# A change to a kernel

A Trainium2 kernel in raw Bass. Each change is traced through the code before it is run; then its result is given, and at the end why.

## The inputs

The reference program's inputs, by name, type and shape:

~~~text
x: float32 [16, 256, 256]
ctx_1024: float32 [16, 256, 256]
mask_1x1xSxS2_ik0: int32 [1, 1, 256, 256]
L0_xattn_Wq: float32 [256, 256]
L0_xattn_bq: float32 [256]
L0_xattn_Wk: float32 [256, 256]
L0_xattn_bk: float32 [256]
L0_xattn_Wv: float32 [256, 256]
L0_xattn_bv: float32 [256]
L0_xattn_Wo: float32 [256, 256]
L0_xattn_bo: float32 [256]
L0_ffn_W_r: float32 [256, 256]
L0_ffn_W_k: float32 [256, 256]
L0_ffn_W_v: float32 [256, 256]
L0_ffn_mu_r: float32 [256]
L0_ffn_mu_k: float32 [256]
L1_xattn_Wq: float32 [256, 256]
L1_xattn_bq: float32 [256]
L1_xattn_Wk: float32 [256, 256]
L1_xattn_bk: float32 [256]
L1_xattn_Wv: float32 [256, 256]
L1_xattn_bv: float32 [256]
L1_xattn_Wo: float32 [256, 256]
L1_xattn_bo: float32 [256]
L1_ffn_router_w: float32 [256, 8]
L1_ffn_router_b: float32 [8]
L1_ffn_W1: float32 [8, 256, 1024]
L1_ffn_b1: float32 [8, 1024]
L1_ffn_W2: float32 [8, 1024, 256]
L1_ffn_b2: float32 [8, 256]
~~~

## The kernel

This version passes the check below. Parts that the changes do not touch are left out, as marked.

~~~python
from contextlib import ExitStack
import numpy as np
import concourse.bass as bass
from concourse import mybir
F32 = mybir.dt.float32
BF16 = mybir.dt.bfloat16
F32R = mybir.dt.float32r
I32 = mybir.dt.int32
U32 = mybir.dt.uint32
ALU = mybir.AluOpType
ACT = mybir.ActivationFunctionType
AX = mybir.AxisListType
P = 128
B, S, D = 16, 256, 256
H = 16
DK = D // H
QT = S // P
NT = B * QT
KC = D // P
HC = P // DK
G = 4
E, FF = 8, 1024
FC = FF // P
R = 2 * P
RT = R // P
SLOT_TILES = (2 * B * S + E * (R - 1)) // R
# ... lines 27 to 33 left out
def keep_rows(dve, kit, tiles, upd, xnew, stats, aggr, x_ready, i):
    n = upd.shape[1]
    dve.tensor_tensor(xnew[:, :, :], kit.x[:, tiles, :], upd[:, :, :], ALU.add).then_inc(x_ready, 1)
    dve.wait_ge(x_ready, 3 * i + 1)
    for t in range(n):
        last = dve.bn_stats(stats[:, t, :], xnew[:, t, :])
    last.then_inc(x_ready, 1)
    dve.wait_ge(x_ready, 3 * i + 2)
    dve.tensor_scalar(kit.x[:, tiles, :], xnew[:, :, :], 1.0, None, ALU.mult)
    for t in range(n):
        last = dve.bn_aggr(aggr[:, t, :], stats[:, t, :])
    last.then_inc(x_ready, 1)
    dve.wait_ge(x_ready, 3 * i + 3)
    dve.tensor_scalar(kit.mv[:, tiles, :], aggr[:, :, :], 1.0, None, ALU.mult)
class Split:
    def __init__(self, nc, ctx, name, parts_d, part_of_pair, zero=None):
        def sb(n, shape, dt=BF16):
            return ctx.enter_context(nc.sbuf_tensor(f"{name}_{n}", shape, dt))
        def sem(n):
            return nc.alloc_semaphore(f"{name}_{n}")
        self.parts_d, self.part_of_pair = parts_d, part_of_pair
        if zero is not None:
            self.zero = zero
            self.whole = sb("whole", [P, KC, S], F32)
# ... lines 58 to 60 left out
        self.rest = sb("rest", [P, KC, S], F32)
        self.parts = sb("parts", [P, 2, 3, KC, S])
        self.stacked = sb("stacked", [PAIRS * DK, 2, H, S])
        self.parting, self.parted = sem("parting"), sem("parted")
        self.written, self.stacks = [sem("written0"), sem("written1")], [sem("stack0"), sem("stack1")]
    def take(self, act, b, ps, bias):
        if not isinstance(b, int) or b > 0:
            act.wait_ge(self.parted, b)
        for c in range(KC):
            last = act.activation(self.whole[:, c, :], ps[:, c, :], ACT.Identity, bias=bias[:, c:c + 1])
        last.then_inc(self.taken, 1)
    def split(self, eng, b, par):
        high, middle, low = (self.parts[:, par, j, :, :] for j in range(3))
        eng.wait_ge(self.taken, b + 1)
        if not isinstance(b, int) or b >= 2:
            eng.wait_ge(self.written[par], (b - par) * 8)
        eng.tensor_tensor(high, self.whole[:, :, :], self.zero[:, 0:1].unsqueeze(2).to_broadcast([P, KC, S]), ALU.add)\
# ... lines 78 to 83 left out
    def free_parts(self, eng, b, par):
        if not isinstance(b, int) or b >= 2:
# ... lines 86 to 98 left out
    def take_middle(self, act, b, par):
        act.wait_ge(self.rested, b + 1)
        act.activation(self.parts[:, par, 1, :, :], self.rest[:, :, :], ACT.Copy).then_inc(self.middles, 1)
# ... lines 102 to 105 left out
    def stack(self, sp, b, par):
# ... lines 107 to 110 left out
        rows = self.parts_d[par].rearrange("j (d h) t -> j d h t", h=H)
        i = 0
        for n in (3, 2, 1):
            j = self.part_of_pair[i]
            src = rows[j:j + 1, :, :, :].to_broadcast([n, DK, H, S]) if self.part_of_pair is K_PART else rows[j:j + n, :, :, :]
# ... lines 116 to 119 left out
def attend_keys(nc, kit, d):
    U = H // 2
    n4 = NT // 4
    PARTS = slice(0, n4), slice(n4, NT)
    with ExitStack() as ctx:
        def sb(name, shape, dt=F32):
            return ctx.enter_context(nc.sbuf_tensor("a_" + name, shape, dt))
        def sem(name):
            return nc.alloc_semaphore("a_" + name)
# ... lines 129 to 131 left out
        all_stats = sb("all_stats", [P, NT, 6])
        added = sb("added", [P, QT, D])
        mask_i = sb("mask_i", [P, QT, S], I32)
        mask_b = sb("mask_b", [P, QT, S], BF16)
        ident_b = sb("ident_b", [P, P], BF16)
        seen = sb("seen", [P, 3, QT])
        rstd = sb("rstd", [P, 2, NT])
        zeros = sb("zeros", [P, D])
        ctxT = sb("ctxT", [P, 2, KC, S])
        centred, xn = sb("centred", [P, QT, D]), sb("xn", [P, QT, D])
        xnT = sb("xnT", [P, KC, S])
# ... lines 143 to 145 left out
        pr = sb("pr", [P, 2, 4, S])
        prT = sb("prT", [P, 2, 2, QT, S])
        oT = sb("oT", [P, 2, H // G, S])
        rden = sb("rden", [P, QT, H])
        on = sb("on", [P, QT, D])
        onT = sb("onT", [P, KC, S])
# ... lines 152 to 154 left out
        ps_step = ctx.enter_context(nc.psum_tensor("a_ps_step", [P, 512], F32))
        ps_o = ctx.enter_context(nc.psum_tensor("a_ps_o", [P, 512], F32))
        ps_s = ctx.enter_context(nc.psum_tensor("a_ps_s", [P, 2, 2, QT, S], F32))
        ps_t = ctx.enter_context(nc.psum_tensor("a_ps_t", [P, 2, QT, S], F32))
        step4 = ps_step[:, :].rearrange("p (a b) -> p a b", a=2)
        w_in, misc_in, ident_in = sem("w_in"), sem("misc_in"), sem("ident_in")
# ... lines 161 to 166 left out
        centred_ready, xn_ready, xnT_ps, xnT_ready = sem("centred_ready"), sem("xn_ready"), sem("xnT_ps"), sem("xnT_ready")
# ... lines 168 to 174 left out
        y_ps, upd_ready, x_ready = sem("y_ps"), sem("upd_ready"), sem("x_ready")
        block = ctx.enter_context(nc.Block())
        def batches(eng, body):
            body(0, 0, True, False)
            with eng.Fori(1, B - 2, 2) as b:
                body(b, 1, False, False)
                body(b + 1, 0, False, False)
            body(B - 1, 1, False, True)
        @block.sync
        def _(sp):
            def load_x(i):
                sp.dma_start(kit.x[:, n4 * i:n4 * (i + 1), :],
                             d["x"][P * n4 * i:P * n4 * (i + 1), :].rearrange("(t p) c -> p t c", p=P)).then_inc(x_in[i], 16)
            load_x(0)
            for buf, w in ((wk, "wkT"), (wq, "wqT"), (wv, "wvT"), (wo, "woT")):
                sp.dma_start(buf[:, :, :], d[w].rearrange("(c p) n -> p c n", p=P)).then_inc(w_in, 16)
            def load(b, par):
                sp.dma_start(ctxT[:, par, :, :], d["ctxT"][:, bass.ds(b * S, S)].rearrange("(c p) n -> p c n", p=P))\
# ... lines 193 to 202 left out
            with sp.Fori(2, B - 1, 2) as b:
# ... lines 204 to 212 left out
        def _(act):
            act.dma_start(kit.ident[:, :], kit.ident_d).then_inc(ident_in, 16)
            act.dma_start(mask_i[:, :, :], d["mask"].rearrange("(t p) k -> p t k", p=P)).then_inc(misc_in, 16)
            for buf, n in ((bq, "bq"), (bk, "bk"), (bv, "bv")):
                act.dma_start(buf[:, :], d[n]).then_inc(misc_in, 16)
            for t in range(QT):
                act.dma_start(added[:, t, :], d["bo"]).then_inc(misc_in, 16)
# ... lines 220 to 223 left out
            act.wait_ge(misc_in, 16 * (4 + QT))
            def step_xnT(b):
                act.wait_ge(xnT_ps, b + 1)
                act.activation(xnT[:, :, :], step4, ACT.Copy).then_inc(xnT_ready, 1)
            def step_k(b):
                act.wait_ge(k_ps, b + 1)
                k.take(act, b, step4, bk)
            def step_q(b):
                act.wait_ge(q_ps, b + 1)
                q.take(act, b, step4, bq)
# ... lines 234 to 246 left out
            def body(b, par, first, last):
                for u in range(U):
# ... lines 249 to 256 left out
                    if u == 6 and not first:
                        act.wait_ge(onT_ps, b)
                        act.activation(onT[:, :, :], step4, ACT.Copy).then_inc(onT_ready, 1)
                    act.wait_ge(t_ps, 2 * (b * U + u) + 2)
                    act.activation(prT[:, u % 2, 1, :, :], ps_t[:, 1, :, :], ACT.Copy).then_inc(prT_act, 1)
            batches(act, body)
            act.wait_ge(onT_ps, B)
            act.activation(onT[:, :, :], step4, ACT.Copy).then_inc(onT_ready, 1)
        @block.gpsimd
        def _(pool):
# ... lines 267 to 269 left out
            def normalize(b):
                if not isinstance(b, int) or b > 0:
                    pool.wait_ge(xnT_ps, b)
                rows = bass.ds(QT * b, QT)
                pool.tensor_tensor(centred[:, :, :], kit.x[:, rows, :], kit.mv[:, rows, 0:1].to_broadcast([P, QT, D]),
                                   ALU.subtract).then_inc(centred_ready, 1)
                pool.wait_ge(centred_ready, b + 1)
                pool.tensor_tensor(xn[:, :, :], centred[:, :, :],
                                   rstd[:, 0, rows].unsqueeze(2).to_broadcast([P, QT, D]), ALU.mult).then_inc(xn_ready, 1)
# ... lines 279 to 286 left out
            with pool.Fori(2, B - 1, 2) as b:
# ... lines 288 to 292 left out
        def _(dve):
            def statistics(i):
                tiles = range(NT)[PARTS[i]]
                for t in tiles:
                    if t % n4 == 0:
                        dve.wait_ge(x_in[t // n4], 16)
# ... lines 299 to 307 left out
            dve.tensor_copy(ident_b[:, :], kit.ident[:, :]).then_inc(setup, 1)
            dve.wait_ge(sd_ready, 1)
            dve.reciprocal(rstd[:, 0, PARTS[0]], rstd[:, 1, PARTS[0]]).then_inc(setup, 1)
            dve.wait_ge(misc_in, 16 * (4 + QT))
# ... lines 312 to 330 left out
            def maxima(b, u, par):
                n = b * U + u
                if not isinstance(b, int) or n >= 2:
                    dve.wait_ge(pr_ready, 2 * (n - 1))
                for i in range(2):
                    rows = slice(QT * i, QT * (i + 1))
                    dve.wait_ge(s_ps, 2 * n + i + 1)
                    dve.tensor_reduce(mx[:, par, rows], ps_s[:, par, i, :, :], AX.X, ALU.max).then_inc(mx_ready, 1)
                    dve.wait_ge(mx_ready, 2 * n + i + 1)
                    dve.tensor_scalar(nmx[:, par, rows], mx[:, par, rows], -SCALE, None, ALU.mult).then_inc(nmx_ready, 1)
# ... lines 341 to 360 left out
            def body(b, par, first, last):
                for u in range(U):
# ... lines 363 to 377 left out
                    if u == 7 and not first:
                        keep_rows(dve, kit, bass.ds(QT * (b - 1), QT), upd, xnew, stats, aggr, x_ready, b - 1)
            def take_group(group, par):
                dve.tensor_copy(oT[:, par, group, :], ps_o[:, 0:S]).then_inc(oT_ready, 1)
            batches(dve, body)
            dve.wait_ge(o_ps, B * H // G)
            take_group(H // G - 1, 1)
            step_back(B - 1, 0)
            step_back(B - 1, 1)
            step_y(B - 1)
            keep_rows(dve, kit, bass.ds(QT * (B - 1), QT), upd, xnew, stats, aggr, x_ready, B - 1)
        @block.tensor
        def _(pe):
            pe.wait_ge(ident_in, 16)
            pe.wait_ge(w_in, 64)
# ... lines 393 to 396 left out
            def step_xnT(b):
                pe.wait_ge(xn_ready, b + 1)
                for c in range(KC):
                    for t in range(QT):
                        last = pe.transpose(step4[:, c, P * t:P * (t + 1)], xn[:, t, P * c:P * (c + 1)], kit.ident[:, :])
# ... lines 402 to 409 left out
            def step_q(b):
                pe.wait_ge(xnT_ready, b + 1)
                for m in range(KC):
                    last = product(step4[:, m, :], lambda c: wq[:, c, P * m:P * (m + 1)], lambda c: xnT[:, c, :], KC)
# ... lines 414 to 419 left out
            def step_back(b, par, half, bank_free):
                pe.wait_ge(*bank_free)
                pe.wait_ge(oT_ready, b * (H // G) + 2 * half + 2)
                for t in range(QT):
                    for i in range(2):
                        last = pe.transpose(ps_step[:, (2 * t + i) * P:(2 * t + i + 1) * P],
                                            oT[:, par, 2 * half + i, P * t:P * (t + 1)], kit.ident[:, :])
                last.then_inc(back_ps, 1)
            def step_onT(b, bank_free):
                pe.wait_ge(*bank_free)
                pe.wait_ge(on_ready, 2 * b + 2)
                for c in range(KC):
                    for t in range(QT):
                        last = pe.transpose(step4[:, c, P * t:P * (t + 1)], on[:, t, P * c:P * (c + 1)], kit.ident[:, :])
# ... lines 434 to 448 left out
            def turn(b, u, i):
                n = b * U + u
                pe.wait_ge(pr_ready, 2 * n + i + 1)
                if not isinstance(b, int) or n >= 1:
                    pe.wait_ge((prT_dve, prT_act)[i], n)
                for k in range(QT):
                    for t in range(QT):
                        last = pe.transpose(ps_t[:, i, k, P * t:P * (t + 1)],
                                            pr[:, u % 2, 2 * i + t, P * k:P * (k + 1)], kit.ident[:, :])
                last.then_inc(t_ps, 1)
            def values(b, u, par):
# ... lines 460 to 462 left out
                if u % 2 == 0 and (not isinstance(b, int) or n >= 2):
# ... lines 464 to 466 left out
                for k in range(QT):
                    for i in range(2):
                        h = 2 * u + i
                        j = 2 * DK * (h % G)
                        last = pe.matmul(ps_o[j:j + 2 * DK, 0:S], va[:, par, k, h, :], prT[:, u % 2, i, k, :],
# ... lines 472 to 484 left out
            def body(b, par, first, last):
                for u in range(U):
# ... lines 487 to 505 left out
                    for i in range(2):
                        turn(b, u, i)
# ... lines 508 to 518 left out
            values(B - 1, U - 1, 1)
            step_back(B - 1, 1, 0, (upd_ready, B))
            step_back(B - 1, 1, 1, (on_ready, 2 * B - 1))
            step_onT(B - 1, (on_ready, 2 * B))
            step_y(B - 1)
def channel_mix(nc, kit, d):
    with ExitStack() as ctx:
        def sb(name, shape, dt=F32):
            return ctx.enter_context(nc.sbuf_tensor("b_" + name, shape, dt))
        def sem(name):
            return nc.alloc_semaphore("b_" + name)
        def psum(name):
            return ctx.enter_context(nc.psum_tensor("b_" + name, [P, 2, S], F32))
        wr, wk, wv = (sb(n, [P, KC, D]) for n in ("wr", "wk", "wv"))
        mu, rest = sb("mu", [P, 2, KC]), sb("rest", [P, 2, KC])
        rstd = sb("rstd", [P, 2, NT])
        xn = sb("xn", [P, QT, D])
        xT = sb("xT", [P, KC, S + 1])
        part = sb("part", [P, 2, KC, S])
        mix = sb("mix", [P, 2, 2, KC, S])
        kk = sb("kk", [P, KC, S])
# ... lines 540 to 544 left out
        ps_x, ps_r, ps_k, ps_y = (psum(n) for n in ("ps_x", "ps_r", "ps_k", "ps_y"))
        w_in, mu_in = sem("w_in"), sem("mu_in")
        setup, sd_ready = sem("setup"), sem("sd_ready")
        xn_ready, x_ps, xT_ready, part_ready = sem("xn_ready"), sem("x_ps"), sem("xT_ready"), sem("part_ready")
        mixed = sem("mixed")
        k_ps, kk_ready, r_ps, gate_ready = sem("k_ps"), sem("kk_ready"), sem("r_ps"), sem("gate_ready")
        y_ps, upd_ready, x_ready = sem("y_ps"), sem("upd_ready"), sem("x_ready")
        block = ctx.enter_context(nc.Block())
        def batches(eng, body):
            body(0, 0, False)
            with eng.Fori(1, B - 2, 2) as b:
                body(b, 1, False)
                body(b + 1, 0, False)
            body(B - 1, 1, True)
        @block.sync
        def _(sp):
            for i, n in enumerate(("mu_r", "mu_k")):
                sp.dma_start(mu[:, i, :], d[n]).then_inc(mu_in, 16)
            for buf, w in ((wk, "wkT"), (wr, "wrT"), (wv, "wvT")):
                sp.dma_start(buf[:, :, :], d[w].rearrange("(c p) n -> p c n", p=P)).then_inc(w_in, 16)
# ... lines 565 to 572 left out
        def _(act):
# ... lines 574 to 576 left out
            def turned(b):
                act.wait_ge(x_ps, b + 1)
                if not isinstance(b, int) or b > 0:
                    act.wait_ge(mixed, b)
                act.activation(xT[:, :, 1:S + 1], ps_x[:, :, :], ACT.Copy).then_inc(xT_ready, 1)
                for i in range(2):
                    for c in range(KC):
                        last = act.activation(part[:, i, c, :], ps_x[:, c, :], ACT.Copy, scale=mu[:, i, c:c + 1])
                last.then_inc(part_ready, 1)
            def gates(b):
                act.wait_ge(r_ps, b + 1)
                if not isinstance(b, int) or b > 0:
# ... lines 589 to 597 left out
        def _(dve):
# ... lines 599 to 605 left out
            def normalize(b):
                if not isinstance(b, int) or b > 0:
                    dve.wait_ge(x_ps, b)
                for t in range(QT):
                    last = dve.tensor_scalar(xn[:, t, :], kit.x[:, QT * b + t, :], kit.mv[:, QT * b + t, 0:1],
                                             rstd[:, 0, bass.ds(QT * b + t, 1)], ALU.subtract, ALU.mult)
                last.then_inc(xn_ready, 1)
            def mixing(b, par):
                dve.wait_ge(xT_ready, b + 1)
                dve.wait_ge(part_ready, b + 1)
                for i in range(2):
                    for c in range(KC):
                        last = dve.scalar_tensor_tensor(out=mix[:, par, i, c, :], in0=xT[:, c, 0:S],
# ... lines 619 to 623 left out
            def body(b, par, last):
# ... lines 625 to 636 left out
                keep_rows(dve, kit, bass.ds(QT * b, QT), upd, xnew, stats, aggr, x_ready, b)
            batches(dve, body)
        @block.tensor
        def _(pe):
            pe.wait_ge(w_in, 48)
            def turn(b):
                pe.wait_ge(xn_ready, b + 1)
                if not isinstance(b, int) or b > 0:
                    pe.wait_ge(part_ready, b)
                for c in range(KC):
                    for t in range(QT):
                        last = pe.transpose(ps_x[:, c, P * t:P * (t + 1)], xn[:, t, P * c:P * (c + 1)], kit.ident[:, :])
                last.then_inc(x_ps, 1)
            turn(0)
            def body(b, par, last):
# ... lines 652 to 657 left out
                if not isinstance(b, int) or b > 0:
                    pe.wait_ge(gate_ready, b)
                for t in range(QT):
                    for c in range(KC):
                        mm = pe.matmul(ps_r[:, t, :], mix[:, par, 0, c, P * t:P * (t + 1)], wr[:, c, :],
                                       start=c == 0, stop=c == KC - 1)
                mm.then_inc(r_ps, 1)
                if not last:
                    turn(b + 1)
                pe.wait_ge(kk_ready, 2 * b + 2)
                if not isinstance(b, int) or b > 0:
# ... lines 669 to 675 left out
def attend_heads(nc, kit, d):
# ... lines 677 to 679 left out
    HV = 12
    W = G * P
    with ExitStack() as ctx:
        def sb(name, shape, dt=F32):
            return ctx.enter_context(nc.sbuf_tensor("c_" + name, shape, dt))
        def sem(name):
            return nc.alloc_semaphore("c_" + name)
        wq, wk, wv = (sb(n, [P, KC, D]) for n in ("wq", "wk", "wv"))
        wo = sb("wo", [P, H // G, D])
        bq, bk = sb("bq", [P, KC]), sb("bk", [P, KC])
        bv, bo = sb("bv", [P, D]), sb("bo", [P, D])
        minus_i = sb("minus_i", [P, P], BF16)
        rstd = sb("rstd", [P, 2, NT])
        shift_mean = sb("shift_mean", [P, 2, NT])
        ctxT = sb("ctxT", [P, 2, KC, S])
        xn = sb("xn", [P, QT, D])
        xnT = sb("xnT", [P, KC, S])
        q, k = Split(nc, ctx, "c_q", kit.q_parts_d, Q_PART), Split(nc, ctx, "c_k", kit.k_parts_d, K_PART)
        va = sb("va", [P, 2, QT, H, 2 * DK])
        mx = sb("mx", [P, 2, P])
        mxb = sb("mxb", [P, P], BF16)
        pr = sb("pr", [P, U, H, P])
        tree = sb("tree", [P, HALF, P])
        den, rden = sb("den", [P, 2, P]), sb("rden", [P, 2, P])
        oT = sb("oT", [P, H // G, P])
        upd, xnew = sb("upd", [P, 1, D]), sb("xnew", [P, 1, D])
        stats, aggr = sb("stats", [P, 1, 6]), sb("aggr", [P, 1, 2])
        ps_a = ctx.enter_context(nc.psum_tensor("c_ps_a", [P, 2, S], F32))
# ... lines 708 to 714 stand in the diff
        k_ps, q_ps, v_ps, v_ready = sem("k_ps"), sem("q_ps"), sem("v_ps"), sem("v_ready")
        s_ps, halves_ready, max_ready, shifted = sem("s_ps"), sem("halves_ready"), sem("max_ready"), sem("shifted")
        e_ready, tree_ready, den_ready, rden_ready = sem("e_ready"), sem("tree_ready"), sem("den_ready"), sem("rden_ready")
        pr_dve, pr_pool, pv_done = sem("pr_dve"), sem("pr_pool"), sem("pv_done")
        oT_ready, y_ps, upd_ready, x_ready = sem("oT_ready"), sem("y_ps"), sem("upd_ready"), sem("x_ready")
        block = ctx.enter_context(nc.Block())
        def batches(eng, body):
            body(0, 0, True, False)
            with eng.Fori(1, B - 2, 2) as b:
                body(b, 1, False, False)
                body(b + 1, 0, False, False)
            body(B - 1, 1, False, True)
        @block.sync
        def _(sp):
            for buf, w in ((wk, "wkT"), (wq, "wqT"), (wv, "wvT"), (wo, "woT")):
                sp.dma_start(buf[:, :, :], d[w].rearrange("(c p) n -> p c n", p=P)).then_inc(w_in, 16)
# ... lines 731 to 736 stand in the diff
                k.stack(sp, b, b)
                q.stack(sp, b, b)
            with sp.Fori(2, B - 1, 2) as b:
                for i in range(2):
                    sp.wait_ge(v_ready, b + i - 1)
# ... lines 742 to 747 stand in the diff
                act.dma_start(buf[:, :], d[n]).then_inc(misc_in, 16)
            act.wait_ge(setup, 1)
            act.activation(rstd[:, 1, :], rstd[:, 0, :], ACT.Sqrt).then_inc(sd_ready, 1)
            act.wait_ge(misc_in, 16 * 4)
            act.wait_ge(upd_ready, 1)
            def step_xnT(b):
                act.wait_ge(xnT_ps, b + 1)
                act.activation(xnT[:, :, :], ps_b[:, :, :], ACT.Copy).then_inc(xnT_ready, 1)
            def normalize(b):
                for t in range(QT):
                    tile = bass.ds(QT * b + t, 1)
                    last = act.activation(xn[:, t, :], kit.x[:, tile, :].rearrange("p t c -> p (t c)"), ACT.Identity,
                                          bias=shift_mean[:, 1, tile], scale=rstd[:, 0, tile])
                last.then_inc(xn_ready, 1)
            def numerators(b, i):
                n = b * U + i
                if not isinstance(b, int) or b > 0:
                    act.wait_ge(pv_done, n - U + 1)
                act.wait_ge(shifted, n + 1)
                for half in range(2):
                    hs = slice(HALF * half, HALF * (half + 1))
                    act.activation(pr[:, i, hs, :], ps_s[:, hs, :], ACT.Exp, scale=SCALE).then_inc(e_ready, 1)
            def take_o(j):
                act.wait_ge(pv_done, 2 * j + 2)
                if not isinstance(j, int) or j > 0:
                    act.wait_ge(y_ps, j)
                act.activation(oT[:, :, :], ps_o[:, :, :], ACT.Copy).then_inc(oT_ready, 1)
            normalize(0)
# ... lines 776 to 797 left out
            take_o(2 * B - 1)
        @block.gpsimd
        def _(pool):
            pool.memset(va[:, :, :, :, :], 0.0).then_inc(zeros_ready, 1)
            def add_heads(n, i, early):
                if not isinstance(n, int) or n > 0:
# ... lines 804 to 810 left out
                if not early:
# ... lines 812 to 825 left out
            probabilities(B * U - 1, U - 1)
        @block.vector
        def _(dve):
            dve.tensor_scalar(rstd[:, 0, :], kit.mv[:, :, 1], EPS, None, ALU.add).then_inc(setup, 1)
            dve.tensor_scalar(minus_i[:, :], kit.ident[:, :], -1.0, None, ALU.mult).then_inc(setup, 1)
            dve.wait_ge(misc_in, 16 * 4)
# ... lines 832 to 852 left out
            def denominators(n, i, early):
                dve.wait_ge(den_ready, n + 1)
                if not early:
# ... lines 856 to 865 left out
            def keep(j):
                dve.wait_ge(upd_ready, j + 2)
                keep_rows(dve, kit, bass.ds(j, 1), upd, xnew, stats, aggr, x_ready, j)
# ... lines 869 to 893 left out
            probabilities(B * U - 2, U - 2)
            denominators(B * U - 1, U - 1, False)
            probabilities(B * U - 1, U - 1)
            for j in (2 * B - 2, 2 * B - 1):
# ... lines 898 to 900 left out
        def _(pe):
            pe.wait_ge(setup, 2)
            pe.wait_ge(w_in, 64)
# ... lines 904 to 907 left out
            def step_xnT(b):
                pe.wait_ge(xn_ready, b + 1)
                for c in range(KC):
                    for t in range(QT):
                        last = pe.transpose(ps_b[:, c, P * t:P * (t + 1)], xn[:, t, P * c:P * (c + 1)], kit.ident[:, :])
# ... lines 913 to 918 left out
            def step_q(b):
                pe.wait_ge(xnT_ready, b + 1)
                for m in range(KC):
                    last = product(ps_b[:, m, :], lambda c: wq[:, c, P * m:P * (m + 1)], lambda c: xnT[:, c, :], KC)
# ... lines 923 to 930 left out
            def scores(b, i, par):
# ... lines 932 to 936 left out
                for h in range(H):
                    if h % HALF == 0 and (not isinstance(b, int) or n > 0):
# ... lines 939 to 952 left out
            def values(b, i, par):
# ... lines 954 to 957 left out
                if k == 0 and (not isinstance(b, int) or n > 0):
# ... lines 959 to 996 left out
                        step_y(2 * b - 2)
                    if i == 2 and not first:
                        pe.wait_ge(upd_ready, 2 * b)
                        step_y(2 * b - 1)
                    if i == 3 and not last:
                        pe.wait_ge(q.rested, b + 2)
                        step_v(b + 1, 1 - par)
            batches(pe, body)
            values(B - 1, 2, 1)
            values(B - 1, 3, 1)
            pe.wait_ge(upd_ready, 2 * B - 1)
            step_y(2 * B - 2)
            pe.wait_ge(upd_ready, 2 * B)
            step_y(2 * B - 1)
def route(nc, kit, d):
    PAIR = 2
    NJ = NT // PAIR
    with ExitStack() as ctx:
        def sb(name, shape, dt=F32):
            return ctx.enter_context(nc.sbuf_tensor("r_" + name, shape, dt))
        def sem(name):
            return ctx.enter_context(nc.semaphore("r_" + name))
        wr, br = sb("wr", [P, KC, E]), sb("br", [P, E])
        order = sb("order", [P, E])
        tile_no = sb("tile_no", [P, SLOT_TILES])
        before = sb("before", [P, P])
        before_b, ones_b = sb("before_b", [P, P], BF16), sb("ones_b", [P, P], BF16)
# ... lines 1024 to 1030 stand in the diff
        first_at = sb("first_at", [P, NT])
        one_hot = sb("one_hot", [P, 2, NT, E])
        taken = sb("taken", [P, NT, E], BF16)
        ex = sb("ex", [P, NT])
        rank, total, upto = sb("rank", [P, NT, E]), sb("total", [P, NT, E]), sb("upto", [P, NT, E])
        tiles_i, tiles_f = sb("tiles_i", [P, E], I32), sb("tiles_f", [P, E])
        upto_e, start_e = sb("upto_e", [P, E]), sb("start_e", [P, E])
# ... lines 1038 to 1048 stand in the diff
        pick = sem("pick")
# ... lines 1050 to 1069 stand in the diff
            for buf, n in ((br, "br"), (order, "order"), (tile_no, "tile_no"), (before, "before")):
                act.dma_start(buf[:, :], d[n]).then_inc(misc_in, 16)
# ... lines 1072 to 1080 stand in the diff
        def _(dve):
            dve.tensor_scalar(rstd[:, 0, :], kit.mv[:, :, 1], EPS, None, ALU.add).then_inc(setup, 1)
            dve.wait_ge(misc_in, 16 * 5)
            dve.tensor_copy(before_b[:, :], before[:, :]).then_inc(setup, 1)
            dve.memset(ones_b[:, :], 1.0).then_inc(setup, 1)
            dve.memset(ones[:, :], 1.0).then_inc(setup, 1)
            dve.wait_ge(sd_ready, 1)
            dve.reciprocal(rstd[:, 0, :], rstd[:, 1, :]).then_inc(setup, 1)
            dve.wait_ge(setup, 5)
            def rows(j, par):
                for t in range(PAIR):
                    last = dve.tensor_scalar(xn[:, par, t, :], kit.x[:, PAIR * j + t, :], kit.mv[:, PAIR * j + t, 0:1],
                                             rstd[:, 0, bass.ds(PAIR * j + t, 1)], ALU.subtract, ALU.mult)
# ... lines 1094 to 1116 stand in the diff
            order_b = order[:, :].unsqueeze(1).to_broadcast(every)
            def spread(v):
                return v.unsqueeze(2).to_broadcast(every)
            for i in range(2):
                of = low if i else lg
                dve.tensor_reduce(top[:, i, :], of[:, :, :], AX.X, ALU.max).then_inc(pick, 1)
                dve.wait_ge(pick, 4 * i + 1)
                dve.tensor_tensor(hit[:, :, :], of[:, :, :], spread(top[:, i, :]), ALU.is_equal).then_inc(pick, 1)
                dve.wait_ge(pick, 4 * i + 2)
                dve.tensor_tensor(hit[:, :, :], hit[:, :, :], order_b, ALU.mult).then_inc(pick, 1)
                dve.wait_ge(pick, 4 * i + 3)
                dve.tensor_reduce(first_at[:, :], hit[:, :, :], AX.X, ALU.min).then_inc(place, 1)
                dve.wait_ge(place, 3 * i + 1)
                dve.tensor_tensor(one_hot[:, i, :, :], order_b, spread(first_at[:, :]), ALU.is_equal).then_inc(place, 1)
                dve.wait_ge(place, 3 * i + 2)
                if i == 0:
                    dve.tensor_scalar(low[:, :, :], one_hot[:, 0, :, :], -3e38, None, ALU.mult).then_inc(place, 1)
                    dve.wait_ge(place, 3)
                    dve.tensor_tensor(low[:, :, :], low[:, :, :], lg[:, :, :], ALU.add).then_inc(pick, 1)
                    dve.wait_ge(pick, 4)
                else:
                    dve.tensor_tensor(taken[:, :, :], one_hot[:, 0, :, :], one_hot[:, 1, :, :], ALU.add).then_inc(taken_ready, 1)
                    dve.tensor_tensor(first_at[:, :], top[:, 1, :], top[:, 0, :], ALU.subtract).then_inc(pick, 1)
            dve.wait_ge(ex_ready, 1)
            dve.tensor_scalar(top[:, 0, :], ex[:, :], 1.0, None, ALU.add).then_inc(pick, 1)
            dve.wait_ge(pick, 9)
            dve.reciprocal(kit.gate[:, 0, :], top[:, 0, :]).then_inc(pick, 1)
            dve.wait_ge(pick, 10)
            dve.tensor_tensor(kit.gate[:, 1, :], kit.gate[:, 0, :], ex[:, :], ALU.mult).then_inc(pick, 1)
            dve.wait_ge(counts_ps, 1)
            dve.tensor_copy(rank[:, :, :], ps_r[:, :].rearrange("p (t e) -> p t e", e=E)).then_inc(place, 1)
            dve.tensor_copy(total[:, :, :], ps_n[:, :].rearrange("p (t e) -> p t e", e=E)).then_inc(place, 1)
            dve.wait_ge(place, 7)
            for e in range(E):
# ... lines 1151 to 1154 left out
            dve.tensor_scalar(tiles_i[:, :], upto[:, NT - 1, :], float(R - 1), None, ALU.add).then_inc(place, 1)
# ... lines 1156 to 1161 left out
            dve.tensor_tensor_scan(upto_e[:, :], ones[:, 0:E], tiles_f[:, :], 0.0, ALU.mult, ALU.add).then_inc(place, 1)
# ... lines 1163 to 1165 left out
            dve.tensor_scalar(start_e[:, :], start_e[:, :], float(R), None, ALU.mult).then_inc(place, 1)
            dve.wait_ge(place, 16)
            dve.tensor_tensor(rank[:, :, :], rank[:, :, :], start_e[:, :].unsqueeze(1).to_broadcast(every), ALU.add)\
                .then_inc(place, 1)
            dve.wait_ge(place, 17)
            for i in range(2):
                dve.tensor_tensor(hit[:, :, :], one_hot[:, i, :, :], rank[:, :, :], ALU.mult).then_inc(place, 1)
                dve.wait_ge(place, 18 + 3 * i)
                dve.tensor_reduce(slot_f[:, :], hit[:, :, :], AX.X, ALU.add).then_inc(place, 1)
                dve.wait_ge(place, 19 + 3 * i)
                dve.tensor_copy(kit.slot[:, i, :], slot_f[:, :]).then_inc(place, 1)
                dve.wait_ge(place, 20 + 3 * i)
            whole = [P, SLOT_TILES, E]
            dve.tensor_tensor(past[:, :, :], tile_no[:, :].unsqueeze(2).to_broadcast(whole),
                              upto_e[:, :].unsqueeze(1).to_broadcast(whole), ALU.is_ge).then_inc(place, 1)
            dve.wait_ge(place, 24)
            dve.tensor_reduce(past_n[:, :], past[:, :, :], AX.X, ALU.add).then_inc(place, 1)
            dve.wait_ge(place, 25)
            dve.tensor_scalar(kit.expert[:, :], past_n[:, :], float(E - 1), None, ALU.min).then_inc(place, 1)
            dve.wait_ge(place, 26)
        @block.gpsimd
        def _(pool):
            pool.wait_ge(place, 23)
            for i in range(2):
                for t in range(NT):
                    pool.indirect_dma_start(out=kit.sorted_d, out_offset=bass.IndirectOffsetOnAxis(ap=kit.slot[:, i, t:t + 1], axis=0),
                                            in_=kit.x[:, t, :], in_offset=None).then_inc(moved, 16)
            pool.wait_ge(moved, 16 * 2 * NT)
# ... lines 1194 to 1223 stand in the diff
            pe.matmul(ps_r[:, :], before_b[:, :], flat, start=True, stop=True)
            pe.matmul(ps_n[:, :], ones_b[:, :], flat, start=True, stop=True).then_inc(counts_ps, 1)
def experts(nc, kit, d):
    T = SLOT_TILES
    PAIRS_F = FC // 2
    TERMS = ((0, 0), (1, 0), (0, 1))
    with ExitStack() as ctx:
        def sb(name, shape, dt=F32):
            return ctx.enter_context(nc.sbuf_tensor("e_" + name, shape, dt))
        def sem(name):
            return ctx.enter_context(nc.semaphore("e_" + name))
        w1 = [sb(f"w1_{n}", [P, KC, FF], F32R) for n in ("high", "low")]
        w2 = [sb(f"w2_{n}", [P, FC, D], F32R) for n in ("high", "low")]
        rows = sb("rows", [P, RT, D])
        rowsT = [sb(f"rowsT{i}", [P, KC, R], F32R) for i in range(2)]
        b1 = sb("b1_now", [P, FC])
        h = sb("h", [P, 2, 2, R])
        hT = [sb(f"hT{i}", [P, 2, 2, R], F32R) for i in range(2)]
        y = sb("y", [P, RT, D])
        ps_x = ctx.enter_context(nc.psum_tensor("e_ps_x", [P, KC, R], F32))
        ps_h = ctx.enter_context(nc.psum_tensor("e_ps_h", [P, FC, R], F32))
        ps_y = ctx.enter_context(nc.psum_tensor("e_ps_y", [P, RT, D], F32))
        rows_in, y_out = sem("rows_in"), sem("y_out")
        x_ps, xT_high, xT_ready = sem("x_ps"), sem("xT_high"), sem("xT_ready")
        w1_high, w1_ready, w2_high, w2_ready = sem("w1_high"), sem("w1_ready"), sem("w2_high"), sem("w2_ready")
        b1_ready = sem("b1_ready")
        h_ps, h_whole, h_high, h_ready = sem("h_ps"), sem("h_whole"), sem("h_high"), sem("h_ready")
        y_ps, y_ready = sem("y_ps"), sem("y_ready")
        block = ctx.enter_context(nc.Block())
        def expert_of(eng, j):
            return eng.value_load(kit.expert[0:1, bass.ds(j, 1)], min_val=0, max_val=E - 1)
        def tiles(eng, body):
            body(0, True, False)
            with eng.Fori(1, T - 1) as j:
# ... lines 1258 to 1264 left out
        def _(sp):
            def load(j):
                sp.dma_start(rows[:, :, :], kit.sorted_d[bass.ds(j * R, R), :].rearrange("(t p) c -> p t c", p=P))\
                    .then_inc(rows_in, 16)
            load(0)
            def body(j, first, last):
                if not last:
                    sp.wait_ge(x_ps, j + 1)
                    load(j + 1)
                sp.wait_ge(y_ready, j + 1)
                sp.dma_start(kit.outs_d[bass.ds(j * R, R), :].rearrange("(t p) c -> p t c", p=P), y[:, :, :])\
# ... lines 1276 to 1279 left out
        def _(act):
            def rows_high(j):
                act.wait_ge(x_ps, j + 1)
                act.activation(rowsT[0][:, :, :], ps_x[:, :, :], ACT.Copy).then_inc(xT_high, 1)
# ... lines 1284 to 1294 left out
            def high(j, p, first):
# ... lines 1296 to 1299 left out
                act.activation(hT[0][:, p % 2, :, :], h[:, p % 2, :, :], ACT.Copy).then_inc(h_high, 1)
# ... lines 1301 to 1309 left out
        def _(pool):
# ... lines 1311 to 1314 left out
            with pool.Fori(0, T) as j:
# ... lines 1316 to 1319 left out
        def _(dve):
# ... lines 1321 to 1334 left out
            def rows_low(j):
                dve.wait_ge(xT_high, j + 1)
                dve.tensor_tensor(rowsT[1][:, :, :], ps_x[:, :, :], rowsT[0][:, :, :].bitcast(F32), ALU.subtract)\
# ... lines 1338 to 1344 left out
            def finish(j, first):
# ... lines 1346 to 1349 left out
                dve.tensor_tensor(y[:, :, :], ps_y[:, :, :], kit.b2[:, bass.ds(e, 1), :].to_broadcast([P, RT, D]),
# ... lines 1351 to 1389 left out
        def _(pe):
            def turn_rows(j):
                pe.wait_ge(rows_in, 16 * (j + 1))
                for c in range(KC):
                    for t in range(RT):
                        last = pe.transpose(ps_x[:, c, P * t:P * (t + 1)], rows[:, t, P * c:P * (c + 1)], kit.ident[:, :])
                last.then_inc(x_ps, 1)
# ... lines 1397 to 1432 left out
def combine(nc, kit, out):
    N = 4
    with ExitStack() as ctx:
        x = ctx.enter_context(nc.sbuf_tensor("f_x", [P, NT, D], F32, side="right"))
# ... lines 1437 to 1441 left out
        n4 = NT // 4
        @block.sync
        def _(sp):
            for i in range(4):
                sp.dma_start(x[:, n4 * i:n4 * (i + 1), :],
                             kit.x_d[P * n4 * i:P * n4 * (i + 1), :].rearrange("(t p) c -> p t c", p=P)).then_inc(x_in[i], 16)
            for i in range(8):
                sp.wait_ge(x_in[4 * i // n4], 16)
# ... lines 1450 to 1454 left out
        def _(pool):
            for t in range(NT):
# ... lines 1457 to 1459 left out
                for i in range(2):
                    pool.indirect_dma_start(out=y[:, t % N, i, :], out_offset=None, in_=kit.outs_d,
                                            in_offset=bass.IndirectOffsetOnAxis(ap=kit.slot[:, i, t:t + 1], axis=0))\
                        .then_inc(y_in[t % N], 16)
        @block.vector
        def _(dve):
            for t in range(NT):
                if t % n4 == 0:
                    dve.wait_ge(x_in[t // n4], 16)
# ... lines 1469 to 1474 left out
def network(nc, d, out):
    with ExitStack() as ctx:
        kit = Kit()
        x_rows = ctx.enter_context(ExitStack())
        kit.x = x_rows.enter_context(nc.sbuf_tensor("x_rows", [P, NT, D], F32, side="right"))
        kit.mv = ctx.enter_context(nc.sbuf_tensor("mean_var", [P, NT, 2], F32))
        kit.ident = ctx.enter_context(nc.sbuf_tensor("identity", [P, P], F32))
        kit.ident_d = d["ident"]
        kit.sorted_d = nc.dram_tensor("sorted_rows", [SLOT_TILES * R, D], F32, kind="Internal").ap()
        kit.outs_d = nc.dram_tensor("expert_rows", [SLOT_TILES * R, D], F32, kind="Internal").ap()
        kit.q_parts_d = nc.dram_tensor("q_parts", [2, 3, D, S], BF16, kind="Internal").ap()
        kit.k_parts_d = nc.dram_tensor("k_parts", [2, 3, D, S], BF16, kind="Internal").ap()
        kit.x_d = nc.dram_tensor("x_waiting", [NT * P, D], F32, kind="Internal").ap()
# ... lines 1488 to 1493 left out
        with ExitStack() as moe:
            kit.w1 = moe.enter_context(nc.sbuf_tensor("w1", [P, E, KC, FF], F32))
            kit.w2 = moe.enter_context(nc.sbuf_tensor("w2", [P, E, FC, D], F32))
            kit.b1 = moe.enter_context(nc.sbuf_tensor("b1", [P, E, FC], F32))
            kit.b2 = moe.enter_context(nc.sbuf_tensor("b2", [P, E, D], F32))
            kit.gate = moe.enter_context(nc.sbuf_tensor("gate", [P, 2, NT], F32))
            kit.slot = moe.enter_context(nc.sbuf_tensor("slot", [P, 2, NT], U32))
            kit.expert = moe.enter_context(nc.sbuf_tensor("expert", [P, SLOT_TILES], I32))
            kit.w_in = moe.enter_context(nc.semaphore("w_in"))
# ... lines 1503 to 1506 left out
def kernel(**inputs):
# ... lines 1508 to 1517 left out
    a = {"x": z["x"].reshape(B * S, D), "ctxT": turned(z["ctx_1024"].reshape(B * S, D)),
         "mask": z["mask_1x1xSxS2_ik0"].reshape(S, S), "ident": np.eye(P, dtype=np.float32)}
# ... lines 1520 to 1535 left out
    a["D_b1"] = np.ascontiguousarray(z["L1_ffn_b1"].reshape(E, FC, P).transpose(2, 0, 1))
    a["D_b2"] = to_all(z["L1_ffn_b2"])
    a["D_wr"], a["D_br"] = z["L1_ffn_router_w"], to_all(z["L1_ffn_router_b"])
    a["D_order"] = to_all(np.arange(-E, 0, dtype=np.float32))
# ... lines 1540 to 1543 left out
    out = nc.dram_tensor("out", [B * S, D], F32, kind="ExternalOutput").ap()
    network(nc, d, out)
    r = run_bass_kernel_spmd(nc, [{"in_" + k: v for k, v in a.items()}], core_ids=[0])
    return r.results[0]["out"].reshape(B, S, D)
~~~

## The check

Each version is built for the chip and then run in the instruction-level simulator with its race detector on. The run must end, and the outputs must be finite and agree with the reference within bounds. A version can fail by a data race, a semaphore race, a deadlock, NaN or inf, wrong values, a read of memory that it has not written, or a refusal by the build. The simulator fills memory that was never written with NaN and refuses most reads of bytes that still belong to an earlier tile.

## Change 1, to the kernel above

~~~diff
--- before.py
+++ after.py
@@ -708,7 +708,7 @@
         ps_b = ctx.enter_context(nc.psum_tensor("c_ps_b", [P, 2, S], F32))
         ps_o = ctx.enter_context(nc.psum_tensor("c_ps_o", [P, H // G, P], F32))
         ps_s = ctx.enter_context(nc.psum_tensor("c_ps_s", [P, H, P], F32))
-        w_in, misc_in = sem("w_in"), sem("misc_in")
+        w_in, misc_in, x_saved = sem("w_in"), sem("misc_in"), sem("x_saved")
         ctx_in = [sem("ctx_in0"), sem("ctx_in1")]
         setup, sd_ready, zeros_ready = sem("setup"), sem("sd_ready"), sem("zeros_ready")
         xn_ready, xnT_ps, xnT_ready = sem("xn_ready"), sem("xnT_ps"), sem("xnT_ready")
@@ -731,6 +731,10 @@
             def load(b, par):
                 sp.dma_start(ctxT[:, par, :, :], d["ctxT"][:, bass.ds(b * S, S)].rearrange("(c p) n -> p c n", p=P))\
                     .then_inc(ctx_in[par], 16)
+            def save_x(b):
+                sp.wait_ge(x_ready, 3 * QT * (b + 1))
+                sp.dma_start(kit.x_d[bass.ds(b * S, S), :].rearrange("(t p) c -> p t c", p=P),
+                             kit.x[:, bass.ds(QT * b, QT), :]).then_inc(x_saved, 16)
             load(0, 0)
             load(1, 1)
             for b in range(2):
@@ -742,6 +746,10 @@
                     load(b + i, i)
                     k.stack(sp, b + i, i)
                     q.stack(sp, b + i, i)
+                    save_x(b + i - 2)
+            save_x(B - 2)
+            save_x(B - 1)
+            sp.wait_ge(x_saved, 16 * B)
         @block.scalar
         def _(act):
             for buf, n in ((bq, "bq"), (bk, "bk"), (bv, "bv"), (bo, "bo")):
@@ -1024,7 +1032,7 @@
         ones = sb("ones", [P, NT])
         rstd = sb("rstd", [P, 2, NT])
         xn = sb("xn", [P, 2, PAIR, D])
-        xnT = sb("xnT", [P, KC, PAIR * P])
+        xnT = sb("xnT", [P, 2, KC, PAIR * P])
         lg = sb("lg", [P, NT, E])
         low, hit = sb("low", [P, NT, E]), sb("hit", [P, NT, E])
         top = sb("top", [P, 2, NT])
@@ -1038,11 +1046,11 @@
         slot_f = sb("slot_f", [P, NT])
         past = sb("past", [P, SLOT_TILES, E])
         past_n = sb("past_n", [P, SLOT_TILES])
-        ps_x = ctx.enter_context(nc.psum_tensor("r_ps_x", [P, KC, PAIR * P], F32))
-        ps_l = ctx.enter_context(nc.psum_tensor("r_ps_l", [P, PAIR, E], F32))
+        ps_x = ctx.enter_context(nc.psum_tensor("r_ps_x", [P, 2, KC, PAIR * P], F32))
+        ps_l = ctx.enter_context(nc.psum_tensor("r_ps_l", [P, 2, 512 // E, E], F32))
         ps_r = ctx.enter_context(nc.psum_tensor("r_ps_r", [P, NT * E], F32))
         ps_n = ctx.enter_context(nc.psum_tensor("r_ps_n", [P, NT * E], F32))
-        misc_in, x_saved = sem("misc_in"), [sem(f"x_saved{i}") for i in range(4)]
+        misc_in = sem("misc_in")
         setup, sd_ready = sem("setup"), sem("sd_ready")
         xn_ready, xn_kept, x_ps, xnT_ready = sem("xn_ready"), sem("xn_kept"), sem("x_ps"), sem("xnT_ready")
         l_ps, lg_ready = sem("l_ps"), sem("lg_ready")
@@ -1050,20 +1058,14 @@
         ex_ready, taken_ready, counts_ps, place = sem("ex_ready"), sem("taken_ready"), sem("counts_ps"), sem("place")
         moved = sem("moved")
         block = ctx.enter_context(nc.Block())
-        n4 = NT // 4
         @block.sync
         def _(sp):
-            for i in range(4):
-                sp.dma_start(kit.x_d[P * n4 * i:P * n4 * (i + 1), :].rearrange("(t p) c -> p t c", p=P),
-                             kit.x[:, n4 * i:n4 * (i + 1), :]).then_inc(x_saved[i], 16)
             for e in range(E):
                 sp.dma_start(kit.w1[:, e, :, :], d["w1"][e].rearrange("(c p) f -> p c f", p=P)).then_inc(kit.w_in, 16)
                 sp.dma_start(kit.w2[:, e, :, :], d["w2"][e].rearrange("(f p) n -> p f n", p=P)).then_inc(kit.w_in, 16)
             for buf, n in ((kit.b1, "b1"), (kit.b2, "b2")):
                 sp.dma_start(buf[:, :, :], d[n]).then_inc(kit.w_in, 16)
             sp.wait_ge(kit.w_in, 16 * (2 * E + 2))
-            for i in range(4):
-                sp.wait_ge(x_saved[i], 16)
         @block.scalar
         def _(act):
             act.dma_start(wr[:, :, :], d["wr"].rearrange("(c p) e -> p c e", p=P)).then_inc(misc_in, 16)
@@ -1072,9 +1074,16 @@
             act.wait_ge(setup, 1)
             act.activation(rstd[:, 1, :], rstd[:, 0, :], ACT.Sqrt).then_inc(sd_ready, 1)
             act.wait_ge(misc_in, 16 * 5)
-            with act.Fori(0, NJ) as j:
+            def take(j, par, early):
                 act.wait_ge(x_ps, j + 1)
-                act.activation(xnT[:, :, :], ps_x[:, :, :], ACT.Copy).then_inc(xnT_ready, 1)
+                if not early:
+                    act.wait_ge(l_ps, j - 1)
+                act.activation(xnT[:, par, :, :], ps_x[:, par, :, :], ACT.Copy).then_inc(xnT_ready, 1)
+            take(0, 0, True)
+            take(1, 1, True)
+            with act.Fori(2, NJ - 1, 2) as j:
+                take(j, 0, False)
+                take(j + 1, 1, False)
             act.wait_ge(pick, 8)
             act.activation(ex[:, :], first_at[:, :], ACT.Exp).then_inc(ex_ready, 1)
         @block.vector
@@ -1094,23 +1103,19 @@
                 last.then_inc(xn_ready, 1)
                 dve.wait_ge(xn_ready, j + 1)
                 dve.tensor_scalar(kit.x[:, bass.ds(PAIR * j, PAIR), :], xn[:, par, :, :], 1.0, None, ALU.mult).then_inc(xn_kept, 1)
-            for i in range(4):
-                dve.wait_ge(x_saved[i], 16)
             rows(0, 0)
-            def logits(j):
+            def logits(j, par):
                 dve.wait_ge(l_ps, j + 1)
-                dve.tensor_tensor(lg[:, bass.ds(PAIR * j, PAIR), :], ps_l[:, :, :],
+                dve.tensor_tensor(lg[:, bass.ds(PAIR * j, PAIR), :], ps_l[:, par, 0:PAIR, :],
                                   br[:, :].unsqueeze(1).to_broadcast([P, PAIR, E]), ALU.add).then_inc(lg_ready, 1)
             rows(1, 1)
-            logits(0)
             with dve.Fori(2, NJ - 1, 2) as j:
-                dve.wait_ge(x_ps, j - 1)
-                rows(j, 0)
-                logits(j - 1)
-                dve.wait_ge(x_ps, j)
-                rows(j + 1, 1)
-                logits(j)
-            logits(NJ - 1)
+                for i in range(2):
+                    dve.wait_ge(x_ps, j + i - 1)
+                    rows(j + i, i)
+                    logits(j + i - 2, i)
+            logits(NJ - 2, 0)
+            logits(NJ - 1, 1)
             dve.wait_ge(lg_ready, NJ)
             dve.wait_ge(xn_kept, NJ)
             every = [P, NT, E]
@@ -1194,30 +1199,37 @@
         @block.tensor
         def _(pe):
             pe.wait_ge(misc_in, 16 * 5)
-            def turn(j, par):
+            def turn(j, par, early):
                 pe.wait_ge(xn_ready, j + 1)
+                if not early:
+                    pe.wait_ge(xnT_ready, j - 1)
                 for c in range(KC):
                     for t in range(PAIR):
-                        last = pe.transpose(ps_x[:, c, P * t:P * (t + 1)], xn[:, par, t, P * c:P * (c + 1)], kit.ident[:, :])
+                        last = pe.transpose(ps_x[:, par, c, P * t:P * (t + 1)], xn[:, par, t, P * c:P * (c + 1)],
+                                            kit.ident[:, :])
                 last.then_inc(x_ps, 1)
-            def logits(j):
+            def logits(j, par, early):
                 pe.wait_ge(xnT_ready, j + 1)
-                if not isinstance(j, int) or j > 0:
-                    pe.wait_ge(lg_ready, j)
+                if not early:
+                    pe.wait_ge(lg_ready, j - 1)
                 for t in range(PAIR):
                     for c in range(KC):
-                        last = pe.matmul(ps_l[:, t, :], xnT[:, c, P * t:P * (t + 1)], wr[:, c, :],
+                        last = pe.matmul(ps_l[:, par, t, :], xnT[:, par, c, P * t:P * (t + 1)], wr[:, c, :],
                                          start=c == 0, stop=c == KC - 1)
                 last.then_inc(l_ps, 1)
-            turn(0, 0)
-            logits(0)
-            with pe.Fori(1, NJ - 2, 2) as j:
-                turn(j, 1)
-                logits(j)
-                turn(j + 1, 0)
-                logits(j + 1)
-            turn(NJ - 1, 1)
-            logits(NJ - 1)
+            turn(0, 0, True)
+            turn(1, 1, True)
+            logits(0, 0, True)
+            turn(2, 0, False)
+            logits(1, 1, True)
+            with pe.Fori(3, NJ - 2, 2) as j:
+                turn(j, 1, False)
+                logits(j - 1, 0, False)
+                turn(j + 1, 0, False)
+                logits(j, 1, False)
+            turn(NJ - 1, 1, False)
+            logits(NJ - 2, 0, False)
+            logits(NJ - 1, 1, False)
             pe.wait_ge(taken_ready, 1)
             pe.wait_ge(setup, 3)
             flat = taken[:, :, :].rearrange("p t e -> p (t e)")
~~~

### Trace

**1. The diff, hunk by hunk.**
- `attend_heads`: new semaphore `x_saved`.
- New `save_x(b)` on SP: waits `x_ready >= 3*QT*(b+1)`, DMAs `kit.x` tiles `2b, 2b+1` to `kit.x_d`, adds 16 to `x_saved`.
- `save_x(b+i-2)` in the SP loop, two more after it, final wait `x_saved >= 16*B`.
- `route`: `xnT` gains a parity axis.
- `ps_x` gains a parity axis; `ps_l` becomes `[P, 2, 64, 8]`; the list `x_saved` goes.
- `route` SP: four saves and four waits removed.
- ACT: `take(j, par, early)`, with a new wait on `l_ps`.
- DVE: `x_saved` waits removed; `logits` lags `rows` by two.
- PE: `turn` and `logits` take parity, `turn` runs one ahead, a new wait on `xnT_ready` in `turn`, and the wait on `lg_ready` in `logits` goes from `j` to `j - 1`.

**2. What `x_ready` counts in `attend_heads`.** `keep(j)` calls `keep_rows(..., bass.ds(j, 1), ..., x_ready, j)`, one tile per call, j = 0..31. Each call increments `x_ready` three times: on the add into `xnew` (3j+1), the last `bn_stats` (3j+2), the last `bn_aggr` (3j+3). Batch b owns tiles 2b and 2b+1, so the last value of tile 2b+1 is 3(2b+1)+3 = 6b+6, equal to `3 * QT * (b + 1)`. For b = 0 this is 6; for b = 15 it is 96 = 3·32, the final count. The wait values are right and reachable.

**3. Does 6b+6 cover the write of `kit.x`?** The write is `dve.tensor_scalar(kit.x[:, tiles, :], xnew[:, :, :], 1.0, None, ALU.mult)`. It carries no `then_inc`. The next DVE instruction is `bn_aggr(aggr[:, t, :], stats[:, t, :])`, whose completion gives 3j+3. For tile 2b the write is followed by three DVE self-waits of the next call. For tile 2b+1 only the neighbouring `bn_aggr` follows, so the question is whether its completion implies that the earlier write has landed. The Trainium skill, "PSUM — Partial Sum Buffer", states that the VectorE queue is strict FIFO and that an increment attached to an engine instruction fires on that instruction's completion. The stale-read warning in "VectorE: DVE Perf Modes" concerns a consecutive op with no semaphore between; here the DMA is issued behind a semaphore raised by the later op's completion. On those statements the edge write → `bn_aggr` → `sp.wait_ge(x_ready, 6b+6)` → DMA holds. It is an inherited order, not a direct one, and it stays the thinnest edge of the change.

**4. Later accesses to the saved tiles.** Each tile is written once in this phase, by `keep(j)`. ACT's `normalize` only reads `kit.x`. `route` overwrites `kit.x` in `rows`, and the waits that guarded this were removed; SP now holds `sp.wait_ge(x_saved, 16 * B)` before its part of the block ends. Saves issued: loop b = 2, 4, …, 14 with i = 0, 1 gives 0..13, then 14 and 15: sixteen DMAs, 256 in total. The only wait is on the full 256, which no partial set of completions can meet. The phase calls, lines 1488 to 1493, are left out; the block's end is the same boundary that orders `kit.mv` and `kit.x` between phases. The DRAM rows `b*256..b*256+255` are tiles 2b, 2b+1 under `(t p)`, the layout `combine` reads, and all 4096 rows are written.

**5. Can `save_x` stall SP in a cycle?** With n = b+i, SP loads and stacks batch n, then waits for `keep(2n-3)`. The next SP work is the load and stack of batch n+1. PE runs `step_y(2 * b - 1)` at `i == 2` of body b, so tile 2n-3 is produced in body n-1, which needs stacks up to n-1 and looks ahead to batch n (`q.rested, b + 2`, `step_v(b + 1, ...)`), all issued already. The DVE body that places `keep` is left out. The printed tail `for j in (2 * B - 2, 2 * B - 1)` shows only the last batch's tiles deferred past the loop, a lag of one body, so `keep(2n-3)` falls in body n-1. No printed line makes it depend on SP work for n+1.

**6. PSUM space and banks in `route`.** `ps_x`: 2·2·256·4 = 4096 B, one bank per parity. `ps_l`: 2·64·8·4 = 4096 B, one bank per parity. `ps_r`, `ps_n`: 32·8·4 = 1024 B each. At most six of eight banks; the first two tensors are allocated first and are whole banks, so the parities do not share one. `xnT` grows by 2048 B per partition. `w1` and `w2` take 64 KiB each and `kit.x` takes 32 KiB; the full total is not formed here, and the growth is small.

**7. Loop coverage, NJ = 16.** ACT: 0, 1, then j = 2..14 giving 2..15, parity = index mod 2. DVE `rows`: 0, 1, then 2..15; `logits`: 0..13 in the loop with parity i, then 14 (0), 15 (1). PE `turn`: 0, 1, 2, then `Fori(3, 14, 2)` j = 3..13 giving 3..14, then 15; `logits`: 0, 1, then j-1 and j giving 2..13, then 14, 15. With j odd, `logits(j - 1, 0)` and `turn(j + 1, 0)` are even. Every counter ends at 16, matching `dve.wait_ge(lg_ready, NJ)`.

**8. `ps_x[:, par]`.** `turn(j)` writes it; `take(j)` reads after `x_ps >= j+1`. `turn(j)` reuses the bank read by `take(j-2)`, which makes `xnT_ready` j-1: `pe.wait_ge(xnT_ready, j - 1)` gives 1 for j = 2, 6 for j = 7, 14 for j = 15. Closed by that line.

**9. `xnT[:, par]`.** `take(j)` overwrites what PE `logits(j-2)` read; its last matmul makes `l_ps` j-1, and `act.wait_ge(l_ps, j - 1)` waits for it. The reader waits `xnT_ready >= j+1`. Both parities are written in full before any read.

**10. `ps_l[:, par]`.** PE `logits(j)` writes rows t = 0, 1, exactly the `0:PAIR` that DVE reads after `l_ps >= j+1`. Reuse waits `lg_ready >= j-1`, the completion of DVE `logits(j-2)`; DVE issues them in index order. The two accumulation groups run one after the other, each opening with `start=c == 0`, so no open group loses its bits.

**11. `xn[:, par]`.** `rows(n)` follows `dve.wait_ge(x_ps, n - 1)`, the completion of `turn(n-2)`, the same values as before. DVE's own copy of `xn` from `rows(n-2)` into `kit.x` precedes `rows(n-1)`, whose `dve.wait_ge(xn_ready, n)` waits on a later DVE instruction; that orders it before `rows(n)` writes.

**12. Progress.** PE `turn(0)`, `turn(1)` need `rows(0)`, `rows(1)`, unconditional. `logits(0)` needs `take(0)`. `turn(2)` needs `rows(2)`, which needs `x_ps >= 1`. DVE `logits(0)` needs `l_ps >= 1`; `rows(3)` needs `x_ps >= 2`. `take(2)` needs `x_ps >= 3`, `l_ps >= 1`. `turn(3)` needs `xn_ready >= 4`, `xnT_ready >= 2`. PE `logits(2)` needs `xnT_ready >= 3`, `lg_ready >= 1`. Middle: `turn(8)` needs `rows(8)`, which follows DVE `logits(5)`, which needs PE `logits(5)`, issued before `turn(7)`. End: PE `logits(15)` needs `lg_ready >= 14`, DVE `logits(13)`, which needs PE `logits(13)`, earlier. Every wait points backward.

**13. Forecast.** No certain fault was found: counts, parities, banks and reuse waits agree. Two possible faults remain. First, a data race on `save_x`'s read of tile 2b+1, the riskiest new access, closed by `sp.wait_ge(x_ready, 3 * QT * (b + 1))` through the `bn_aggr` that follows the write in DVE's FIFO. Second, and less likely, a stall of SP through the unprinted DVE body. The version is expected to pass.

Verdict before the run: it passes the check (chance of passing: 70 in 100).

### Result

The version passed the check.

## Why change 1 passed

A near version failed with a data race:

~~~text
PsumBankConflict: PSUM bank conflict (core 0): DVE READ(r_ps_l) and the earlier PE WRITE(r_ps_l) both use PSUM bank 2, partitions 0-31, and nothing orders them: the earlier instruction is PE instruction #5780 and engine DVE is only synchronized with PE instructions through #5772.
Prior Instruction I-5923 :  PE Matmult out=[dt.float32@r_ps_l_set+24:[[32, 128], [1, 8]]] in=[dt.float32@r_wr_set+8:[[16, 128], [1, 8]], dt.float32@r_xnT_set+896:[[1024, 128], [1, 128]]] start_tensor_calc=False stop_tensor_calc=True tile_size=(128, 128) tile_position=(0, 0)  update:S[r_l_ps]++1
[cut]
~~~

From that version to this one:

~~~diff
--- before.py
+++ after.py
@@ -1048,5 +1048,5 @@
         past_n = sb("past_n", [P, SLOT_TILES])
         ps_x = ctx.enter_context(nc.psum_tensor("r_ps_x", [P, 2, KC, PAIR * P], F32))
-        ps_l = ctx.enter_context(nc.psum_tensor("r_ps_l", [P, 2, PAIR, E], F32))
+        ps_l = ctx.enter_context(nc.psum_tensor("r_ps_l", [P, 2, 512 // E, E], F32))
         ps_r = ctx.enter_context(nc.psum_tensor("r_ps_r", [P, NT * E], F32))
         ps_n = ctx.enter_context(nc.psum_tensor("r_ps_n", [P, NT * E], F32))
@@ -1107,5 +1107,5 @@
             def logits(j, par):
                 dve.wait_ge(l_ps, j + 1)
-                dve.tensor_tensor(lg[:, bass.ds(PAIR * j, PAIR), :], ps_l[:, par, :, :],
+                dve.tensor_tensor(lg[:, bass.ds(PAIR * j, PAIR), :], ps_l[:, par, 0:PAIR, :],
                                   br[:, :].unsqueeze(1).to_broadcast([P, PAIR, E]), ALU.add).then_inc(lg_ready, 1)
             rows(1, 1)
~~~

The split of `ps_l` by parity was the easiest place to break. Among DVE's reads of `ps_l`, PE's `logits(j)` waits only for `lg_ready >= j - 1`, DVE's read of pair j-2, and DVE's `logits(j - 1)` waits only for `l_ps >= j`. So PE writes one parity while DVE reads the other, with nothing between them.

The deciding rule is in the Trainium skill, "PSUM — Partial Sum Buffer": two engines in one bank and quadrant collide even on disjoint columns. The message applies the same rule.

The shape `[P, 2, 512 // E, E]` gives each parity 64·8·4 = 2048 B, a whole bank: banks 2 and 3 behind the two banks of `ps_x`. The slice `0:PAIR` limits the read to the written rows.

The near version's `[P, 2, PAIR, E]` is 128 B per partition, both parities in bank 2. I-5923 writes `r_ps_l_set+24`, which is 16 + 8: parity 1, `t` = 1, the matmul that increments `l_ps`. The message is cut before it prints the DVE read. The waits on `l_ps` and `lg_ready` order every parity-1 read against that write, so the read is a parity-0 `logits`, which waits one increment short of it. The gap from #5772 to #5780 is eight PE instructions, which matches the four transposes of one `turn` and the four matmuls of one `logits`. By the skill page such an overlap gives an error status and wrong reads on a chip (not run).

The trace in hindsight. The forecast was right. Steps 6 and 10 decided it: "one bank per parity" and the wait `lg_ready >= j - 1` recount correctly.

Step 13 named `save_x` as the riskiest access; the near version failed on the `ps_l` bank instead, which step 6 had closed without naming the overlap of parities.

Step 3's edge through `bn_aggr` was inferred from queue order; the race detector accepted it, which settles nothing about the chip. Steps 4 and 5 rested on left-out lines (phase calls, the DVE body), and step 6 left the SBUF total unformed; the pass settles them for the simulator and the build: no race, no stall of SP, enough space.

To carry over. To carry over: when a PSUM tensor gains a parity axis so that one engine writes while another reads, compute the bytes per parity and check that each parity has its own 2 KiB bank; reuse waits that reach back to the last access of the same parity leave the newest access of the other parity unordered.
